# Prologue of a two-half chunked GRU kernel: order of bias spreading, bias difference and weight-sum preparation

A Trainium2 kernel in Tile, reviewed for correctness before it was run.

## The reference

~~~python
import numpy as np
import jax
import jax.numpy as jnp
def _softmax(x, axis=-1):
    return jax.nn.softmax(x, axis=axis)
def _gelu(x):
    return jax.nn.gelu(x, approximate=True)
def _silu(x):
    return jax.nn.silu(x)
def _sigmoid(x):
    return jax.nn.sigmoid(x)
def _layernorm(x, axis=-1, eps=1e-05):
    m = jnp.mean(x, axis=axis, keepdims=True)
    v = jnp.var(x, axis=axis, keepdims=True)
    return (x - m) / jnp.sqrt(v + eps)
def _scatter_add(tgt, idx, src, axis=0):
    return tgt.at[idx].add(src)
def _segment_sum(src, seg, n):
    return jax.ops.segment_sum(src, seg, n)
kernel_name = 'mk_cond_resid_d1_seqx_r2_fb1bed'
def setup_inputs(seed: int=0):
    np.random.seed(seed)
    _w = jnp.asarray
    def _rec_inputs():
        import jax
        import jax.numpy as jnp
        _rk = jax.random.key(seed)
        x = -0.000125 + 0.9999 * jax.random.normal(jax.random.fold_in(_rk, 1), (64, 128, 512), jnp.float32)
        _lenS = 128 - jax.random.randint(jax.random.fold_in(_rk, 7), (64,), 0, max(1, 128 // 4) + 1, jnp.int32)
        _lenS2 = 128 - jax.random.randint(jax.random.fold_in(_rk, 8), (64,), 0, max(1, 128 // 4) + 1, jnp.int32)
        cond_1024 = -0.00493535 + 1.00056 * jax.random.normal(jax.random.fold_in(_rk, 11), (64, 512), jnp.float32)
        return (x, cond_1024)
    x, cond_1024 = _rec_inputs()
    def _L0_cond_setup():
        import jax, jax.numpy as jnp
        import numpy as np
        INPUT_DIM = 512
        HIDDEN_DIM = 512
        CHUNK_SIZE = 4
        def _linear_params(key, fan_in, fan_out):
            kw, kb = jax.random.split(key)
            bound = 1.0 / np.sqrt(fan_in)
            W = jax.random.uniform(kw, (fan_in, fan_out), jnp.float32, -bound, bound)
            b = jax.random.uniform(kb, (fan_out,), jnp.float32, -bound, bound)
            return (W, b)
        def _gru_forward(x, h0, Wz, bz, Wr, br, Wh, bh, Wp, bp):
            B, T, D = x.shape
            t = jnp.arange(T)
            do_prop = ((t + 1) % CHUNK_SIZE == 0) & (t < T - 1)
            xs = jnp.transpose(x, (1, 0, 2))
            def step(h, inp):
                x_t, prop = inp
                comb = jnp.concatenate([x_t, h], axis=-1)
                z = jax.nn.sigmoid(comb @ Wz + bz)
                r = jax.nn.sigmoid(comb @ Wr + br)
                comb2 = jnp.concatenate([x_t, r * h], axis=-1)
                h_cand = jnp.tanh(comb2 @ Wh + bh)
                h_new = (1.0 - z) * h + z * h_cand
                h_next = jnp.where(prop, jnp.tanh(h_new @ Wp + bp), h_new)
                return (h_next, h_new)
            _, ys = jax.lax.scan(step, h0, (xs, do_prop))
            return jnp.transpose(ys, (1, 0, 2))
        key = jax.random.key(seed)
        ks = jax.random.split(key, 6)
        x = jax.random.normal(ks[0], (64, 256, INPUT_DIM), jnp.float32)
        h0 = jax.random.normal(ks[1], (64, HIDDEN_DIM), jnp.float32)
        Wz, bz = _linear_params(ks[2], INPUT_DIM + HIDDEN_DIM, HIDDEN_DIM)
        Wr, br = _linear_params(ks[3], INPUT_DIM + HIDDEN_DIM, HIDDEN_DIM)
        Wh, bh = _linear_params(ks[4], INPUT_DIM + HIDDEN_DIM, HIDDEN_DIM)
        Wp, bp = _linear_params(ks[5], HIDDEN_DIM, HIDDEN_DIM)
        return {'x': x, 'h0': h0, 'Wz': Wz, 'bz': bz, 'Wr': Wr, 'br': br, 'Wh': Wh, 'bh': bh, 'Wp': Wp, 'bp': bp}
    _L0_cond_all = _L0_cond_setup()
    _L0_cond_in = {k: v for k, v in _L0_cond_all.items() if k in ('Wz', 'bz', 'Wr', 'br', 'Wh', 'bh', 'Wp', 'bp')}
    del _L0_cond_all
    return {'x': x, 'cond_1024': cond_1024, 'L0_cond_Wz': _L0_cond_in['Wz'], 'L0_cond_bz': _L0_cond_in['bz'], 'L0_cond_Wr': _L0_cond_in['Wr'], 'L0_cond_br': _L0_cond_in['br'], 'L0_cond_Wh': _L0_cond_in['Wh'], 'L0_cond_bh': _L0_cond_in['bh'], 'L0_cond_Wp': _L0_cond_in['Wp'], 'L0_cond_bp': _L0_cond_in['bp']}
def reference(x, cond_1024, L0_cond_Wz, L0_cond_bz, L0_cond_Wr, L0_cond_br, L0_cond_Wh, L0_cond_bh, L0_cond_Wp, L0_cond_bp):
    import jax
    import jax.numpy as jnp
    def _L0_cond_ref(x, h0, Wz, bz, Wr, br, Wh, bh, Wp, bp):
        import jax, jax.numpy as jnp
        import numpy as np
        INPUT_DIM = 512
        HIDDEN_DIM = 512
        CHUNK_SIZE = 4
        def _linear_params(key, fan_in, fan_out):
            kw, kb = jax.random.split(key)
            bound = 1.0 / np.sqrt(fan_in)
            W = jax.random.uniform(kw, (fan_in, fan_out), jnp.float32, -bound, bound)
            b = jax.random.uniform(kb, (fan_out,), jnp.float32, -bound, bound)
            return (W, b)
        def _gru_forward(x, h0, Wz, bz, Wr, br, Wh, bh, Wp, bp):
            B, T, D = x.shape
            t = jnp.arange(T)
            do_prop = ((t + 1) % CHUNK_SIZE == 0) & (t < T - 1)
            xs = jnp.transpose(x, (1, 0, 2))
            def step(h, inp):
                x_t, prop = inp
                comb = jnp.concatenate([x_t, h], axis=-1)
                z = jax.nn.sigmoid(comb @ Wz + bz)
                r = jax.nn.sigmoid(comb @ Wr + br)
                comb2 = jnp.concatenate([x_t, r * h], axis=-1)
                h_cand = jnp.tanh(comb2 @ Wh + bh)
                h_new = (1.0 - z) * h + z * h_cand
                h_next = jnp.where(prop, jnp.tanh(h_new @ Wp + bp), h_new)
                return (h_next, h_new)
            _, ys = jax.lax.scan(step, h0, (xs, do_prop))
            return jnp.transpose(ys, (1, 0, 2))
        return _gru_forward(x, h0, Wz, bz, Wr, br, Wh, bh, Wp, bp)
    x = x + _L0_cond_ref(x, cond_1024, L0_cond_Wz, L0_cond_bz, L0_cond_Wr, L0_cond_br, L0_cond_Wh, L0_cond_bh, L0_cond_Wp, L0_cond_bp)
    return x
_drawn_inputs = setup_inputs
def setup_inputs(seed=0):
    import zlib
    import numpy as np
    out = dict(_drawn_inputs(seed))
    spreads = {}
    factors = {'L0_cond_bz': 28.431,
     'L0_cond_Wr': 23.515,
     'L0_cond_br': 64.0,
     'L0_cond_bh': 4.394,
     'L0_cond_bp': 7.723}
    for name, (base, spread) in spreads.items():
        noise = np.random.default_rng([zlib.crc32(name.encode()), seed]).standard_normal(out[name].shape)
        drawn = base * np.exp(spread * noise) if base else spread * noise
        out[name] = jnp.asarray(drawn.astype(out[name].dtype))
    for name, factor in factors.items():
        out[name] = (out[name] * factor).astype(out[name].dtype)
    return out
~~~

## The kernel before

This version read memory that it had not written, or went out of bounds:

~~~text
RuntimeError: Attempt to read data for sbuf tensor bias_x_92 (id: 18) accessed memory that's partially uninitialized
~~~

~~~python
from contextlib import ExitStack
import concourse.bass as bass
import concourse.tile as tile
from concourse import mybir
from concourse.bass import ts
from concourse.masks import make_identity
from concourse._compat import with_exitstack
F32 = mybir.dt.float32
BF16 = mybir.dt.bfloat16
U16 = mybir.dt.uint16
AF = mybir.ActivationFunctionType
ALU = mybir.AluOpType
PSUM = bass.MemoryType.PSUM
@with_exitstack
def kernel_body(
    ctx: ExitStack,
    tc: tile.TileContext,
    x: bass.AP,
    h0: bass.AP,
    Wz: bass.AP,
    bz: bass.AP,
    Wr: bass.AP,
    br: bass.AP,
    Wh: bass.AP,
    bh: bass.AP,
    Wp: bass.AP,
    bp: bass.AP,
    out: bass.AP,
):
    nc = tc.nc
    B, T, D = x.shape
    H = h0.shape[1]
    P = 128
    S = 2
    V = B // S
    NQ = P // V
    J = H // NQ
    C = 2
    K = D // P
    Q4 = 4
    CHUNK = 4
    FIRST = 2
    LAST = T // Q4 - 1
    R, Z, H_ = range(3)
    assert V * NQ == P and D == H and J == P and T % 8 == 0
    const = ctx.enter_context(tc.tile_pool(name="const", bufs=1))
    xrp = ctx.enter_context(tc.tile_pool(name="xr", bufs=2))
    one = ctx.enter_context(tc.tile_pool(name="one", bufs=1))
    xtp = ctx.enter_context(tc.tile_pool(name="xt", bufs=2))
    mbp = ctx.enter_context(tc.tile_pool(name="mb", bufs=3))
    two = ctx.enter_context(tc.tile_pool(name="two", bufs=2))
    ps_c = ctx.enter_context(tc.tile_pool(name="ps_c", bufs=1, space=PSUM))
    ctx.enter_context(tc.manual_schedule())
    zeros = one.tile([P, 4 * J], BF16, tag="cq", name="zeros")
    nc.vector.memset(zeros, 0.0)
    ones = const.tile([1, V], F32, name="ones")
    nc.gpsimd.memset(ones, 1.0)
    wx = const.tile([P, K, 3, H], F32, name="wx")
    wh = [const.tile([P, K, H], F32, name=f"wh_{i}") for i in range(3)]
    wp = const.tile([P, K, H], F32, name="wp")
    tw_all = const.tile([P, 3, S * NQ * 3 * J // 2], F32, name="tw")
    tw = {
        n: tw_all[:, n - 2].rearrange("p (a q g u) -> p a q g u", a=S, q=NQ, g=3) for n in (2, 3, 4)
    }
    d5 = const.tile([P, S, NQ, 3, J // 2], F32, name="d5")
    din = const.tile([P, 3, NQ, 3, J // 4], F32, name="din")
    tt = const.tile([P, 7, 3, NQ, 3, J // 4], F32, name="tt")
    gates_in = (Wr, Wz, Wh)
    bias_row = tt.rearrange("p a b c d e -> p (a b c d e)")[0:1, : 3 * H].rearrange(
        "p (i n) -> p i n", i=3
    )
    def part(q):
        return slice(q * V, (q + 1) * V)
    def load_x(tile_, t0, n, j=0, engs=(nc.sync, nc.sync)):
        for h in range(S):
            for q in (0, 2, 1, 3):
                engs[q // 2].dma_start(
                    out=tile_[part(q), j : j + n, h, :], in_=x[ts(h, V), t0 : t0 + n, ts(q, J)]
                )
    def load_w(wt, w, k0=0, k1=K, engs=(nc.sync, nc.sync)):
        for q in (0, 2, 1, 3):
            engs[q // 2].dma_start(
                out=wt[part(q), k0:k1, :],
                in_=w[q * P + k0 * V : q * P + k1 * V, :].rearrange("(k e) n -> e k n", e=V),
            )
    both_queues = (nc.sync, nc.scalar)
    xr = {}
    def new_xr(g):
        xr[g] = xrp.tile([P, Q4, S, J], F32, tag="xr", name=f"xr_{g}")
    def load_step(t, engs=both_queues):
        for q in (0, 2, 1, 3):
            engs[q // 2].dma_start(
                out=xr[0][part(q), t], in_=x[:, t, ts(q, J)].rearrange("(h b) u -> b h u", h=S)
            )
    def load_wx(i, k0, k1):
        nc.sync.dma_start(
            out=wx[:, k0:k1, i, :],
            in_=gates_in[i][:D].rearrange("(p k) n -> p k n", k=K)[:, k0:k1],
        )
    h_init = two.tile([P, S, J], F32, tag="h", name="h_init")
    bias_x = const.tile([P, C, S, 3, J // 2], F32, name="bias_x")
    bias_p = const.tile([P, S, J], F32, name="bias_p")
    new_xr(0)
    load_step(0)
    load_wx(R, 0, 2)
    load_step(1, (nc.scalar, nc.scalar))
    for i, b in enumerate((br, bh, bz)):
        nc.gpsimd.dma_start(out=bias_row[:, i, :], in_=b.rearrange("(o n) -> o n", o=1))
    load_wx(R, 2, K)
    dummy = const.tile([1, 1], F32, name="dummy")
    nc.scalar.activation(dummy, ones[:, 0:1], AF.Sigmoid)
    for i in (Z, H_):
        load_wx(i, 0, K)
    load_step(2, (nc.sync, nc.sync))
    held = const.tile([1, 1], F32, name="held")
    nc.gpsimd.tensor_copy(held, wx[0:1, 2, R, 0:1])
    for h in range(S):
        nc.gpsimd.dma_start(
            out=h_init[:, h, :],
            in_=h0[ts(h, V), :].rearrange("b (q j) -> q b j", q=NQ),
        )
    def load_wh(i):
        load_w(wh[i], gates_in[i][D:], engs=both_queues)
    xs = {}
    def load_xs(g):
        if g * Q4 < T:
            xs[g] = one.tile([P, Q4, S, J], F32, tag=f"xs{g % 2}", name=f"xs_{g}")
            load_x(xs[g], g * Q4, Q4)
    def later_loads():
        new_xr(1)
        load_x(xr[1], Q4, Q4)
        load_xs(2)
        load_w(wp, Wp)
        for q in range(NQ):
            nc.sync.dma_start(
                out=bias_p[part(q)],
                in_=bp.rearrange("(o d c j) -> c o d j", o=1, d=2, c=2)[q % 2].broadcast_to(
                    [V, S, J]
                ),
            )
    P_ = 3
    rec = [ps_c.tile([P, 2, 2, J], F32, name=f"rec_{n}") for n in ("0", "1", "z")]
    z = rec[2][:, 1]
    def gate_ps(i, h):
        return rec[2][:, 0] if i == Z else rec[h][:, 0 if i == R else 1]
    scratch = [ps_c.tile([P, 4 * J], F32, name=f"scratch_{n}") for n in "qraxy"]
    q_ps, r_ps, a_ps, *x_two = (
        s[:, : 3 * J].rearrange("p (m h v) -> p m h v", m=2, h=S) for s in scratch
    )
    q_bank, r_bank, a_bank, *x_banks = range(5)
    r_ = scratch[r_bank][:, 3 * J :]
    def quarters(v):
        return v.rearrange("p n (d c j) -> p c n d j", d=2, c=2)
    def spread(bank, rows, which):
        bank = bank.rearrange("p (i d j) -> p i d j", i=2, d=2)
        for h in range(S):
            for c in range(2):
                nc.tensor.matmul(
                    bank[part(2 * h + c), 0 : len(which)],
                    lhsT=ones,
                    rhs=quarters(bias_row[:, rows])[:, c],
                    start=True,
                    stop=True,
                )
        for j, i in enumerate(which):
            nc.scalar.copy(
                bias_x[:, :, :, i, :].rearrange("p n d u -> p d n u"),
                bank[:, j].rearrange("p d (n u) -> p d n u", n=C),
            )
    bias0 = bias_x[:, 0]
    bias_d = const.tile([P, S, 3, J // 2], F32, name="bias_d")
    def idle(n):
        for i in range(n):
            nc.tensor.matmul(
                rec[i // NQ % 3].rearrange("p a d n -> p (a d n)")[part(i % NQ)],
                lhsT=zeros[:, :V],
                rhs=zeros,
                start=True,
                stop=True,
            )
    def products(ps, h, left, rhs, start=False):
        for c in range(2):
            nc.tensor.matmul(
                ps[part(2 * h + c)],
                lhsT=left,
                rhs=rhs(c),
                start=start,
                stop=True,
                skip_group_check=True,
            )
    def gate(i, h, lT, w):
        for k in range(K):
            products(gate_ps(i, h), h, lT[:, h, ts(k, V)], lambda c: quarters(w)[:, c, k])
            yield S * J
    def product(ps, h, lT, w, k, start=False):
        c0, s0 = divmod(k, C)
        products(
            ps.rearrange("p (d j) -> p d j", d=2),
            h,
            lT[:, c0, s0 * B + h * V : s0 * B + (h + 1) * V],
            lambda c: quarters(w)[:, c, k],
            start,
        )
    def crossed(dst, h, i, func):
        for d in range(2):
            nc.scalar.activation(dst[ts(d, 2 * V)], gate_ps(i, h)[ts(h, 2 * V), d, :], func)
    def turn(dst, src):
        nc.vector.transpose(out=dst, in_=src)
    def new_T(tag, name):
        return two.tile([P, S, P], F32, tag=tag, name=name)
    xT = {}
    def join_x(g, i):
        if g * Q4 >= T:
            return
        if g not in xT:
            xT[g] = xtp.tile([P, Q4, C, P], F32, tag="xT", name=f"xT_{g}")
        src = xr[g] if g < FIRST else xs[g]
        nc.vector.transpose(
            out=xT[g][:, i].rearrange("p c (a h b) -> p h (c a) b", a=S, h=S),
            in_=src[:, i].rearrange("p h (e k) -> p h k e", k=K),
        )
    def outer(kb, nb, ka):
        return wx[:, kb * S + ka, :, :].rearrange("p g (q n u) -> p n q g u", q=NQ, n=C)[:, nb]
    OPERAND = {
        1: lambda ka: outer(0, 0, ka),
        2: lambda ka: outer(1, 0, ka),
        3: lambda ka: outer(1, 1, ka),
        4: lambda ka: tw[4][:, ka],
        5: lambda ka: d5[:, ka],
        6: lambda ka: tw[2][:, ka],
        7: lambda ka: tw[3][:, ka],
    }
    def inner(i, ka, na):
        return OPERAND[i](ka)[:, :, :, ts(na, J // 4)]
    def leftover(i):
        return din[:, i - 1] if i <= 3 else inner(i, 0, 1)
    def factor(i, j):
        return {
            1: lambda: inner(i, 0, 0),
            2: lambda: inner(i, 1, 0),
            3: lambda: inner(i, 1, 1),
            4: lambda: tt[:, i - 1, 2],
            5: lambda: leftover(i),
            6: lambda: tt[:, i - 1, 0],
            7: lambda: tt[:, i - 1, 1],
        }[j]()
    def sum_outer(n):
        for ka in range(S):
            if n == 3:
                nc.gpsimd.tensor_sub(tw[3][:, ka], outer(1, 1, ka), outer(0, 1, ka))
            elif n == 2:
                nc.gpsimd.tensor_add(tw[2][:, ka], tw[3][:, ka], outer(0, 0, ka))
            else:
                nc.gpsimd.tensor_sub(tw[4][:, ka], outer(1, 0, ka), tw[2][:, ka])
    def sum_outer_1(eng):
        for ka in range(S):
            eng.tensor_sub(d5[:, ka], outer(0, 1, ka), outer(0, 0, ka))
    def sum_inner(i, eng, gates=slice(0, 3)):
        def of(v):
            return v[:, :, gates]
        t = [of(tt[:, i - 1, n]) for n in range(3)]
        v = {ab: of(inner(i, *ab)) for ab in ((0, 0), (0, 1), (1, 0), (1, 1))}
        eng.tensor_sub(t[1], v[1, 1], v[0, 1])
        eng.tensor_add(t[0], t[1], v[0, 0])
        eng.tensor_sub(t[2], v[1, 0], t[0])
        eng.tensor_sub(of(leftover(i)), v[0, 1], v[0, 0])
    sx = {}
    def four(dst, top, low):
        half = B
        left, right = (lambda v: v[..., :half]), (lambda v: v[..., half:])
        nc.gpsimd.tensor_add(dst[0], left(low), right(low))
        nc.gpsimd.tensor_sub(dst[1], dst[0], left(top))
        nc.gpsimd.tensor_sub(dst[2], left(top), left(low))
        nc.gpsimd.tensor_sub(dst[3], right(top), dst[1])
    def sum_raw12(g):
        v = xT[g]
        sx[g, 12] = one.tile([P, 4, C, B], F32, tag="s12r", name=f"s12r_{g}")
        four([sx[g, 12][:, n] for n in range(4)], v[:, 0], v[:, 1])
    def sum_raw34(g):
        v = xT[g]
        sx[g, 34] = one.tile([P, 4, C, B], F32, tag="s73", name=f"s34r_{g}")
        four([sx[g, 34][:, n] for n in range(4)], v[:, 2], v[:, 3])
    def sum_raw4(g):
        v = xT[g]
        sx[g, 4] = one.tile([P, 4, B], F32, tag="s4r", name=f"s4r_{g}")
        four([sx[g, 4][:, n] for n in range(4)], v[:, 2, 1], v[:, 3, 1])
    def sum_s12(g):
        v = xT[g]
        o = sx[g, "o12"] = one.tile([P, 2, 2, P], F32, tag="o12", name=f"o12_{g}")
        nc.gpsimd.tensor_add(o[:, 0], v[:, 2:4, 0, :], v[:, 2:4, 1, :])
        nc.gpsimd.tensor_sub(o[:, 1], o[:, 0], v[:, 0:2, 0, :])
        s = sx[g, 56] = one.tile([P, 4, 2, B], F32, tag="s56", name=f"s56_{g}")
        four([s[:, n] for n in range(4)], o[:, :, 0], o[:, :, 1])
    def sum_s34(g):
        v = xT[g]
        o = sx[g, "o34"] = one.tile([P, 2, 2, P], F32, tag="o34", name=f"o34_{g}")
        nc.gpsimd.tensor_sub(o[:, 0], v[:, 0:2, 0, :], v[:, 2:4, 0, :])
        nc.gpsimd.tensor_sub(o[:, 1], v[:, 0:2, 1, :], sx[g, "o12"][:, 1])
        s = sx[g, 73] = one.tile([P, 4, 2, B], F32, tag="s73", name=f"s73_{g}")
        four([s[:, n] for n in range(4)], o[:, :, 0], o[:, :, 1])
    def lhs(g, i, j):
        if i in (1, 2):
            rows, s = (xT[g][:, 0, i - 1], xT[g][:, 1, i - 1]), lambda n: sx[g, 12][:, n, i - 1]
        elif i in (8, 9):
            rows, s = (xT[g][:, 2, i - 8], xT[g][:, 3, i - 8]), lambda n: sx[g, 34][:, n, i - 8]
        elif i == 4:
            rows, s = (xT[g][:, 2, 1], xT[g][:, 3, 1]), lambda n: sx[g, 4][:, n]
        else:
            key, tab, n0 = {
                5: ("o12", 56, 0), 6: ("o12", 56, 1), 7: ("o34", 73, 0), 3: ("o34", 73, 1)
            }[i]
            o = sx[g, key][:, n0]
            rows, s = (o[:, 0], o[:, 1]), lambda n: sx[g, tab][:, n, n0]
        if j in (1, 2):
            return rows[0][:, ts(j - 1, B)]
        if j == 4:
            return rows[1][:, ts(1, B)]
        return s({5: 0, 6: 1, 7: 2, 3: 3}[j])
    cp = {}
    G = {}
    def new_cp(q):
        if q not in cp:
            cp[q] = one.tile([P, C, 2, S, 3, J // 2], F32, tag=f"cp{q % 2}", name=f"cp_{q}")
            for b in range(2):
                G[2 * q + b] = cp[q][:, :, b]
    def seed(i, t, h):
        if t < T:
            rows = slice(None) if i == Z else ts(h, 2 * V)
            nc.scalar.copy(
                gate_ps(i, h)[rows].rearrange("p d (c n) -> p d c n", c=C),
                G[t][rows, :, :, i, :].rearrange("p c d n -> p d c n"),
            )
    queue = []
    place = [0, 0]
    reader = {}
    def put(units):
        for unit, cols, bank, end, read in units:
            queue.append((unit, cols, reader.get(bank, -1), end))
            for b in read:
                reader[b] = len(queue) - 1
    def fill(n, h):
        for _ in range(n):
            if place[h] == len(queue):
                return
            unit, cols, after, end = queue[place[h]]
            while h == 0 and after >= place[1]:
                yield 0
            unit(h)
            yield cols
            place[h] += 1
            if h == 1 and end is not None:
                end()
    def banks(t):
        first, second = scratch[:2] if t % 2 == 0 else scratch[2:4]
        return (first[:, : S * J], first[:, S * J :], second[:, : S * J])
    def add_bias(t, gates):
        new_cp(t // 2)
        for i in gates:
            nc.vector.tensor_add(
                G[t][:, :, :, i, :],
                banks(t)[i].rearrange("p (h c n) -> p c h n", h=S, c=C),
                bias_x[:, :, :, i, :],
            )
    def plain_unit(t, e, k, start, end=None, gates=()):
        g, i = divmod(t, Q4)
        bank = (q_bank, q_bank, r_bank) if t % 2 == 0 else (a_bank, a_bank, x_banks[0])
        return (
            lambda h: product(banks(t)[e], h, xT[g][:, i], wx[:, :, e, :], k, start and e != Z),
            S * J,
            bank[e],
            end,
            {bank[e] for e in gates},
        )
    def plain(t, gates=(R, Z, H_)):
        order = [(e, k) for e in gates for k in range(K)]
        if t == Q4 - 1:
            order = [(e, k) for k in range(K) for e in gates]
        return [
            plain_unit(
                t,
                e,
                k,
                k == 0,
                *((lambda: add_bias(t, gates), gates) if t > 1 and (e, k) == order[-1] else ()),
            )
            for e, k in order
        ]
    MB = {}
    TERMS = {8: ((8, 1),), 9: ((9, 2),), 10: ((1, 5), (2, 3)), 11: ((8, 5), (9, 3))}
    def terms(i):
        return TERMS.get(i, ((i, i),))
    def batch(n, ms):
        def runs(ps):
            return ps.rearrange("p m h (g u) -> p m (h g) u", g=3)
        def unit(h, ps, m, j, e, start):
            g, i = ms[m]
            x_, w_ = terms(i)[e]
            right = factor(w_, j)
            products(
                ps[:, m].rearrange("p d (g u) -> p d g u", g=3),
                h,
                lhs(g, x_, j)[:, ts(h, V)],
                lambda c: right[:, c::2],
                start and m == 0 and e == 0,
            )
        def units(ps, j, start):
            return [
                lambda h, m=m, e=e: unit(h, ps, m, j, e, start)
                for m, (_, i) in enumerate(ms)
                for e in range(len(terms(i)))
            ]
        nm = len(ms)
        what = f"{ms[0][0]}_{ms[0][1]}"
        def blocks(b, a):
            return MB[what][:, :nm, b].rearrange("p m h g (a u) -> p m a (h g) u", a=2)[:, :, a]
        def copied(tag, name, ps):
            c = one.tile([P, 2, S, 3 * J // 4], F32, tag=tag, name=f"{name}_{what}")
            nc.scalar.copy(c[:, :nm], ps[:, :nm])
            return c
        x_ps, x_bank = x_two[len(T2) % 2], x_banks[len(T2) % 2]
        T2[what] = q1 = q2 = None
        def end_x():
            MB[what] = mbp.tile([P, 2, 2, S, 3, J // 2], F32, tag="mb", name=f"mb_{what}")
            for m, (g, i) in enumerate(ms):
                M[g, i] = MB[what][:, m]
            T2[what] = copied("cx", "cx", x_ps)
        def end_q():
            nonlocal q1
            q1 = copied("cq", "cq", q_ps)
        def end_r():
            nc.vector.tensor_add(T2[what][:, :nm], r_ps[:, :nm], T2[what][:, :nm])
            nc.vector.tensor_add(blocks(0, 0), runs(a_ps[:, :nm]), runs(q1[:, :nm]))
        def end_q2():
            nonlocal q2
            q2 = copied("cq", "cq2", q_ps)
            nc.vector.tensor_add(blocks(1, 1), runs(q_ps[:, :nm]), runs(T2[what][:, :nm]))
        def end_r2():
            nc.vector.tensor_add(blocks(0, 1), runs(r_ps[:, :nm]), runs(q2[:, :nm]))
            nc.vector.tensor_add(blocks(1, 0), runs(x_ps[:, :nm]), runs(q2[:, :nm]))
        seq = []
        for ps, bank, j, start, end, read in (
            (a_ps, a_bank, 2, True, None, ()),
            (x_ps, x_bank, 7, True, end_x, (x_bank,)),
            (q_ps, q_bank, 1, True, end_q, (q_bank,)),
            (r_ps, r_bank, 5, True, end_r, (r_bank, a_bank)),
            (x_ps, x_bank, 4, False, None, ()),
            (q_ps, q_bank, 6, False, end_q2, (q_bank,)),
            (r_ps, r_bank, 3, False, end_r2, (r_bank, x_bank)),
        ):
            us = units(ps, j, start)
            seq += [(u, 3 * J // 2, bank, None, ()) for u in us[:-1]]
            seq.append((us[-1], 3 * J // 2, bank, end, read))
        return seq
    M = {}
    T2 = {}
    def batches(g):
        if g * Q4 >= T:
            return []
        ms = [(g, i) for i in (1, 2, 6, 5, 7, 3, 4)]
        if g + 1 < LAST:
            ms += [(g + 1, i) for i in (1, 6, 2, 5, 3, 7, 4)]
        else:
            ms.pop()
        return sum((batch((g, n), ms[2 * n : 2 * n + 2]) for n in range(7) if 2 * n < len(ms)), [])
    def flat(v):
        return v.rearrange("p b h g u -> p (b h g u)")
    def add(dst, a, b):
        nc.gpsimd.tensor_add(dst, a, b)
    def with_bias(g, i, v):
        m = M[g, i].rearrange("p b d g u -> p b (d g u)")
        v = v.rearrange("p d g u -> p (d g u)")
        nc.gpsimd.tensor_add(m, m, v.unsqueeze(1).to_broadcast([P, 2, 3 * J]))
    def c_block(g, a, nb):
        new_cp(2 * g + a)
        return flat(cp[2 * g + a][:, nb])
    def m_(g, i):
        return flat(M[g, i])
    def outer_1(g):
        with_bias(g, 1, bias0)
    def outer_c11(g):
        add(c_block(g, 0, 0), m_(g, 1), m_(g, 2))
    def outer_u1(g):
        add(m_(g, 6), m_(g, 6), m_(g, 1))
    def outer_5(g):
        with_bias(g, 5, bias_d)
        add(c_block(g, 0, 1), m_(g, 6), m_(g, 5))
    def outer_c12(g):
        add(c_block(g, 0, 1), c_block(g, 0, 1), m_(g, 3))
    def outer_u2(g):
        add(m_(g, 7), m_(g, 7), m_(g, 6))
    def outer_c22(g):
        add(c_block(g, 1, 1), m_(g, 7), m_(g, 5))
    def outer_c21(g):
        add(c_block(g, 1, 0), m_(g, 7), m_(g, 4))
    def pair_left(a, p1, p2, g=1):
        with_bias(g, p2, bias0)
        add(c_block(g, a, 0), m_(g, p1), m_(g, p2))
    def pair_right(a, p1, x_, g=1):
        with_bias(g, x_, bias_x[:, 1])
        add(c_block(g, a, 1), m_(g, p1), m_(g, x_))
    PLACES = (
        (1, 7, 6), (1, 7, 0), (6, 8, 0), (6, 8, 0), (1, 8, 5), (1, 7, 0), (6, 8, 0), (6, 6, 0),
    )
    HEAD = {0: (4, 6, 0), 1: (8, 6, 0), 2: (16, 12, 0), 3: (8, 6, 8), 4: (6, 8, 0)}
    TAIL = {
        T - 10: (5, 9, 0), T - 9: (1, 7, 5), T - 8: (1, 7, 0), T - 7: (1, 5, 0), T - 6: (0, 5, 0),
        T - 5: (0, 4, 3), T - 4: (0, 5, 0), T - 3: (0, 4, 0), T - 2: (0, 4, 0), T - 1: (0, 0, 0),
    }
    def both(n):
        for _ in range(n):
            for h in range(S):
                for _ in fill(1, h):
                    pass
    def now(units):
        put(units)
        both(len(units))
    first = {i: [plain(t, (i,)) for t in range(2)] for i in (R, Z, H_)}
    idle(48)
    join_x(0, 0)
    now(first[R][0])
    join_x(0, 1)
    now(first[R][1])
    now(first[Z][0])
    for i in (1, 2):
        sum_inner(i, nc.vector, slice(0, 2))
    spread(scratch[3], slice(0, 2), (R, H_))
    nc.gpsimd.tensor_sub(bias_d, bias_x[:, 1], bias0)
    load_wh(R)
    now(first[Z][1])
    for t in range(2):
        add_bias(t, (R,))
    for h in range(S):
        seed(R, 0, h)
    spread(scratch[4], slice(2, 3), (Z,))
    load_step(3, (nc.scalar, nc.scalar))
    for t in range(2):
        add_bias(t, (Z,))
    seed(Z, 0, 0)
    hT = new_T("hT", "hT_init")
    for h in range(S):
        turn(hT[:, h, :], h_init[:, h, :])
    load_wh(Z)
    join_x(0, 2)
    for i in (1, 2):
        sum_inner(i, nc.vector, slice(2, 3))
    now(sum(first[H_], []))
    for t in range(2):
        add_bias(t, (H_,))
    join_x(0, 3)
    sum_outer_1(nc.vector)
    nc.gpsimd.tensor_copy(held, d5[0:1, 1, 0, 0, 0:1])
    for i in (3, 5):
        sum_inner(i, nc.gpsimd)
    sum_outer(3)
    load_wh(H_)
    later_loads()
    put(plain(2, (R, Z)) + plain(3) + plain(2, (H_,)))
    both(6)
    state = {0: (h_init, hT)}
    made = {}
    def shared(t, name, new):
        if (t, name) not in made:
            made[t, name] = new()
        return made[t, name]
    def new_two(name, t):
        return shared(t, name, lambda: two.tile([P, S, J], F32, tag=name, name=f"{name}_{t}"))
    def new_turned(tag, name, t):
        return shared(t, name, lambda: new_T(tag, f"{name}_{t}"))
    def begin(t):
        u = (t - 3) % 8
        even = FIRST + 2 * ((t - 3) // 8)
        if t == 1:
            put(batch((1, 0), [(1, 1), (1, 2)]))
        elif t == 2:
            put(batch((1, 1), [(1, 10), (1, 11)]) + batch((1, 2), [(1, 8), (1, 9)]))
        elif t == 3:
            put(batches(FIRST))
        elif u == 7:
            put(batches(even + 2))
        if t == T - 10:
            put(
                batch((LAST, 0), [(LAST - 1, 4), (LAST, 1)])
                + batch((LAST, 1), [(LAST, 2), (LAST, 10)])
                + plain(T - 1, (R,))[:2]
                + plain(T - 2)
                + plain(T - 1, (R,))[2:]
                + plain(T - 1, (H_,))
                + plain(T - 1, (Z,))
            )
    def behind_r(t, duo, u):
        odd = FIRST + 2 * duo + 1
        if t == 2:
            pair_left(0, 1, 2)
        elif t == 3:
            pair_right(0, 1, 10)
            sum_inner(7, nc.gpsimd)
        if t == 4:
            sum_inner(4, nc.gpsimd)
        if u == 0 and duo >= 1 and odd - 2 < LAST:
            outer_u2(odd - 2)
    def join(t, duo, u, n):
        even, odd = FIRST + 2 * duo, FIRST + 2 * duo + 1
        if t == 1:
            join_x(1, 2 + n)
        elif t == 2:
            join_x(2, n)
        elif t == 4:
            join_x(3, 2 * n)
            join_x(3, 2 * n + 1)
        elif n == 0:
            if duo >= 0 and u in (5, 6):
                join_x(even + 2, u - 5)
            elif duo >= 0 and u == 7:
                join_x(even + 2, 2)
                join_x(even + 2, 3)
            elif duo >= 1 and u == 1:
                join_x(odd, 0)
                join_x(odd, 1)
            elif duo >= 1 and u in (2, 3):
                join_x(odd, u)
    def behind_step(t, duo, u, h_new):
        g, j = divmod(t, Q4)
        even, odd = FIRST + 2 * duo, FIRST + 2 * duo + 1
        if t == T - 7:
            pair_left(0, 1, 2, LAST)
            pair_right(0, 1, 10, LAST)
        if t == 0:
            sum_outer(2)
            sum_outer(4)
        if t == 3:
            pair_left(1, 8, 9)
            pair_right(1, 8, 11)
        if duo >= 0:
            if u == 0 and duo >= 1 and odd - 2 < LAST:
                outer_c22(odd - 2)
                outer_c21(odd - 2)
            if even * Q4 < T:
                if u == 0:
                    sum_s34(even)
                elif u == 1:
                    outer_1(even)
                    outer_c11(even)
                    sum_raw12(odd)
                elif u == 2:
                    outer_u1(even)
                    outer_5(even)
                    sum_raw4(even)
                elif u == 3:
                    outer_c12(even)
                    outer_u2(even)
                    outer_c22(even)
                    if odd < LAST:
                        sum_s12(odd)
                elif u == 4:
                    if odd < LAST:
                        sum_s34(odd)
                    outer_c21(even)
                    if odd < LAST:
                        outer_1(odd)
                elif u == 5 and odd < LAST:
                    sum_raw4(odd)
                elif u == 6 and odd < LAST:
                    outer_u1(odd)
                    outer_c11(odd)
                elif u == 7 and odd < LAST:
                    outer_5(odd)
                    outer_c12(odd)
        if duo >= -1 and (even + 2) * Q4 < T:
            if t == 2 or (u == 6 and duo >= 0):
                sum_raw12(even + 2)
            if u == 7:
                sum_s12(even + 2)
        if t < T - 1:
            nc.gpsimd.tensor_add(xr[g][:, j], xr[g][:, j], h_new)
        n = 0
        if t >= T - CHUNK:
            n = 3 if t == T - 2 else 0
        elif j == Q4 - 1:
            n = 4
        if n:
            for h in range(S):
                for q in range(NQ):
                    nc.sync.dma_start(
                        out=out[ts(h, V), t - n + 1 : t + 1, ts(q, J)],
                        in_=xr[g][part(q), j - n + 1 : j + 1, h, :],
                    )
        if j == 1 and g >= 1 and (g + 1) * Q4 < T:
            new_xr(g + 1)
            load_x(xr[g + 1], (g + 1) * Q4, Q4)
        if t in (1, 2):
            load_xs(t + 2)
        if duo >= 0:
            if u == 3:
                load_xs(odd + 2)
            elif u == 7:
                load_xs(even + 4)
    def half(h):
        for t in range(T):
            g, j = divmod(t, Q4)
            prop = j == CHUNK - 1 and t < T - 1
            last = t == T - 1
            duo, u = divmod(t - 3, 8)
            places = HEAD.get(t) or TAIL.get(t) or PLACES[u]
            if h == 0:
                begin(t)
            h_old, hT = state[t]
            yield from gate(R, h, hT, wh[R])
            if h == 1:
                behind_r(t, duo, u)
            rh, rhT = new_two("rh", t), new_turned("rhT", "rhT", t)
            crossed(r_, h, R, AF.Sigmoid)
            nc.vector.tensor_mul(rh[:, h, :], r_, h_old[:, h, :])
            turn(rhT[:, h, :], rh[:, h, :])
            if t not in (3, T - 5):
                seed(R, t + 1, h)
            if last or t == 0:
                seed(H_, t, h)
            if h == 1:
                join(t, duo, u, 0)
            if t == 0:
                yield from fill(2 * K, h)
            yield from gate(Z, h, hT, wh[Z])
            keep = new_two("keep", t)
            if h == 1:
                for i in range(S):
                    crossed(z[:, i, :], i, Z, AF.Sigmoid)
                nc.vector.scalar_tensor_tensor(
                    out=keep, in0=z, scalar=1.0, in1=h_old, op0=ALU.subtract, op1=ALU.mult
                )
                join(t, duo, u, 1)
                if t == 1:
                    sum_raw34(1)
                    sum_inner(6, nc.gpsimd)
                if last:
                    nc.gpsimd.tensor_sub(xr[g][:, j], xr[g][:, j], keep)
                if t == 0:
                    join_x(1, 0)
                    join_x(1, 1)
                    sum_raw12(1)
                if t == 2:
                    for n in range(2, 4):
                        join_x(2, n)
            yield from fill(places[0], h)
            yield from gate(H_, h, rhT, wh[H_])
            h_new = new_two("h", t)
            cand = new_two("c", t)
            crossed(cand[:, h, :], h, H_, AF.Tanh)
            c = z[:, h, :]
            nc.vector.tensor_mul(c, cand[:, h, :], c)
            if last:
                o = xr[g][:, j, h, :]
                nc.vector.tensor_add(o, c, o)
                (nc.sync, nc.scalar)[h].dma_start(
                    out=out[ts(h, V), t, :].rearrange("b (q n) -> q b n", q=NQ), in_=o
                )
                return
            hT = new_turned("hT", "hT", t)
            nc.vector.tensor_sub(h_new[:, h, :], c, keep[:, h, :])
            turn(hT[:, h, :], h_new[:, h, :])
            if prop:
                nc.scalar.copy(gate_ps(P_, h)[ts(h, 2 * V)], bias_p[ts(h, 2 * V)])
            elif t < T - 2:
                seed(H_, t + 1, h)
            if h == 1 and t != T - 2:
                seed(Z, t + 1, 0)
            state[t + 1] = h_new, hT
            yield from fill(places[1], h)
            if h == 1 and t == T - 2:
                seed(Z, t + 1, 0)
            if prop:
                yield from gate(P_, h, hT, wp)
                h_next = new_two("hprop", t)
                hT = new_turned("hT", "hpT", t)
                crossed(h_next[:, h, :], h, P_, AF.Tanh)
                turn(hT[:, h, :], h_next[:, h, :])
                if t in (3, T - 5):
                    seed(R, t + 1, h)
                seed(H_, t + 1, h)
                state[t + 1] = h_next, hT
                yield from fill(places[2], h)
            if h == 1:
                behind_step(t, duo, u, h_new)
    LAG = 700
    halves = [half(0), half(1)]
    at = [0, LAG]
    live = [True, True]
    while any(live):
        h = 0 if live[0] and (not live[1] or at[0] <= at[1]) else 1
        cost = next(halves[h], None)
        if cost is None:
            live[h] = False
        elif cost == 0:
            at[1] += next(halves[1], 0)
        else:
            at[h] += cost
_INS = [
    "x",
    "cond_1024",
    "L0_cond_Wz",
    "L0_cond_bz",
    "L0_cond_Wr",
    "L0_cond_br",
    "L0_cond_Wh",
    "L0_cond_bh",
    "L0_cond_Wp",
    "L0_cond_bp",
]
_OUTS = [((64, 128, 512), "float32")]
def kernel(**inputs):
    import numpy as _np
    import concourse.bacc as _bacc
    import concourse.tile as _tile
    from concourse import mybir as _mybir
    from concourse.bass_utils import run_bass_kernel_spmd as _run
    nc = _bacc.Bacc("TRN2", target_bir_lowering=False, num_devices=1)
    arrays, args = {}, []
    for name in _INS:
        a = _np.ascontiguousarray(inputs[name])
        arrays[f"in_{name}_dram"] = a
        args.append(nc.dram_tensor(f"in_{name}_dram", a.shape, _mybir.dt.from_np(a.dtype), kind="ExternalInput").ap())
    for i, (shape, dtype) in enumerate(_OUTS):
        dt = _mybir.dt.from_np(_np.dtype(dtype))
        args.append(nc.dram_tensor(f"out_{i}_dram", shape, dt, kind="ExternalOutput").ap())
    with _tile.TileContext(nc) as tc:
        kernel_body(tc, *args)
    r = _run(nc, [arrays], core_ids=[0])
    got = tuple(r.results[0][f"out_{i}_dram"] for i in range(len(_OUTS)))
    return got[0]
~~~

## The change

The kernel runs a 128-step GRU in two batch halves that fill each other's waits, and computes the input products of later steps in Strassen-like batches. The three gate biases are loaded as rows into one partition, spread over all partitions by one-row matmuls with `ones`, and copied into `bias_x`. This version computes `bias_d`, the difference of the two column halves of `bias_x`, after the second `spread`, so that gates R, H and Z are all in place when GpSimd reads them. The rest of the prologue keeps its order, with Vector preparing inner weight sums while the PE works on the first steps.

~~~diff
--- before.py
+++ after.py
@@ -523,16 +523,16 @@
     now(first[Z][0])
     for i in (1, 2):
         sum_inner(i, nc.vector, slice(0, 2))
     spread(scratch[3], slice(0, 2), (R, H_))
-    nc.gpsimd.tensor_sub(bias_d, bias_x[:, 1], bias0)
     load_wh(R)
     now(first[Z][1])
     for t in range(2):
         add_bias(t, (R,))
     for h in range(S):
         seed(R, 0, h)
     spread(scratch[4], slice(2, 3), (Z,))
+    nc.gpsimd.tensor_sub(bias_d, bias_x[:, 1], bias0)
     load_step(3, (nc.scalar, nc.scalar))
     for t in range(2):
         add_bias(t, (Z,))
     seed(Z, 0, 0)
~~~

## The check

The check is the build for the chip, then a run in the instruction-level simulator with its race detector on. The run must end, and the outputs must be finite and agree with the reference within bounds. The ways it can end:

A. it passes
B. a data race: two accesses to the same memory (SBUF, PSUM or DRAM) that nothing orders, a PSUM bank conflict among them
C. a semaphore race: a wait that different increments can meet, or an increment or clear that is not ordered with a wait and can change what the wait sees
D. deadlock or hang: instructions wait on each other for ever, whether the build finds the cycle, the simulator stops, or the run times out
E. NaN or inf turns up in an output or on the way
F. wrong values: finite, but they differ from the reference by more than the check allows
G. a read of memory that was never written or still holds another tile's data, or an access out of bounds
H. the build refuses the kernel: no space, an operand or instruction that the hardware rules do not allow, or a check of the builder such as low-precision accumulation
I. the chip stops the program with an error

## The review, before the run

**The moved instruction.** `spread(scratch[3], slice(0, 2), (R, H_))` fills gate slots 0 and 2 of `bias_x`. `spread(scratch[4], slice(2, 3), (Z,))` fills slot 1. Each loops over `part(2 * h + c)`, which covers all four quadrants, and each ScalarE copy, one per gate in `which`, covers both `C` halves. After the second call every byte of `bias_x` is written, so `bias_d` reads initialised data. No other GpSimd instruction lies between the old and new positions, so the queue order is unchanged. Tile orders the read behind the ScalarE copies. The reported read is cured.

**Source of the spread.** `bias_row` is not a buffer of its own. It is `tt...[0:1, : 3 * H]`, the first 1536 floats of `tt` on partition 0. `tt` is `[P, 7, 3, NQ, 3, J // 4]`, so one `tt[:, i - 1, n]` has 4·3·32 = 384 floats and one `i` has 1152. The bias rows therefore lie over all of `tt[:, 0]` and over `tt[:, 1, 0]`.

The writers of that region are the three GpSimd DMAs and then `sum_inner(i, nc.vector, slice(0, 2))` for `i` in (1, 2). `sum_inner` writes `t = [of(tt[:, i - 1, n]) for n in range(3)]` on all partitions, partition 0 included. Both calls stand before `spread(scratch[3], ...)` in the code. The flat offsets written are n·384 + q·96 + 0..63. Of the 16 runs of 96 floats under the three bias rows, 64 floats in each are replaced: 1024 of 1536 values.

Tile preserves program order here: the Vector write follows the DMA, and the matmul read follows the Vector write. Nothing races and nothing is unwritten. Both `spread` calls simply read weight sums in place of two thirds of `br`, `bh` and `bz`. The later `sum_inner(i, nc.vector, slice(2, 3))` comes after both spreads and does no harm to them.

**Size of the error.** `Wr` is uniform within ±1/32 and scaled by 23.5, so about ±0.73. The sum `v11 - v01 + v00` has a deviation near 0.7 for gate R and near 0.03 for Z. The true `br` spans ±2 and the true `bh` about ±0.14. Preactivations are thus wrong by roughly 0.5 to 1 in most columns. `add_bias` and `with_bias` carry that into every step, so the error appears from step 0. Sigmoid and tanh keep everything finite.

**Other places, checked:**
- PSUM: three `rec` and five `scratch` tiles make exactly eight banks. `idle(48)` sets the bits of every `rec` bank and quadrant before `seed` plus `start=False` gates.
- `plain` lets Z use `start=False` in a bank that R has already cleared in the same quadrants; R is issued first for t = 0 and t = 1.
- `scratch[3]` is read by the copies of `spread` before the H products of t = 1 start there with `start=True`.
- `zeros` shares tag `cq`; its readers in `idle` precede the first `copied("cq", ...)`.
- `tw[3]`, `tw[2]`, `tw[4]` are formed in that order. The in-place `leftover` for i ≥ 4 runs after the outer sums that need the operand.
- The `h` and `hT` tags have two slots each.
- The earlier version built and reached simulation. Moving this one GpSimd instruction adds no cycle here: it passes no other on its queue, the copies it waits for stand before it in the code, and `bias_d` and `bias_x` share no slot with another tile.

**Least trust:** the `sum_inner(..., slice(0, 2))` loop ahead of the first `spread`, because `bias_row` aliases `tt`. No later line reloads the biases.

The remaining risk is a different uninitialised read or race further on, since the earlier run stopped in the prologue.

A 2%, B 2%, C 1%, D 1%, E 1%, F 89%, G 3%, H 1%, I 0%

Forecast: F

## The result

The version gave wrong values.

~~~text
output 0 (64, 128, 512): relative error 2.509e-01 (under 2e-2 is asked for); farthest at (28, 0, 55): -2.110537052154541 for -0.4851793050765991
~~~

## The repair

A later version passed the same check. Against the failing version:

~~~diff
--- before.py
+++ after.py
@@ -66,9 +66,7 @@
     din = const.tile([P, 3, NQ, 3, J // 4], F32, name="din")
     tt = const.tile([P, 7, 3, NQ, 3, J // 4], F32, name="tt")
     gates_in = (Wr, Wz, Wh)
-    bias_row = tt.rearrange("p a b c d e -> p (a b c d e)")[0:1, : 3 * H].rearrange(
-        "p (i n) -> p i n", i=3
-    )
+    bias_row = tw_all.rearrange("p a b -> p (a b)")[0:1, : 3 * H].rearrange("p (i n) -> p i n", i=3)
     def part(q):
         return slice(q * V, (q + 1) * V)
     def load_x(tile_, t0, n, j=0, engs=(nc.sync, nc.sync)):
@@ -111,7 +109,8 @@
     nc.scalar.activation(dummy, ones[:, 0:1], AF.Sigmoid)
     for i in (Z, H_):
         load_wx(i, 0, K)
-    load_step(2, (nc.sync, nc.sync))
+    for t in (2, 3):
+        load_step(t, (nc.sync, nc.sync))
     held = const.tile([1, 1], F32, name="held")
     nc.gpsimd.tensor_copy(held, wx[0:1, 2, R, 0:1])
     for h in range(S):
@@ -532,15 +531,15 @@
         seed(R, 0, h)
     spread(scratch[4], slice(2, 3), (Z,))
     nc.gpsimd.tensor_sub(bias_d, bias_x[:, 1], bias0)
-    load_step(3, (nc.scalar, nc.scalar))
+    load_wh(Z)
     for t in range(2):
         add_bias(t, (Z,))
     seed(Z, 0, 0)
+    load_wh(H_)
+    join_x(0, 2)
     hT = new_T("hT", "hT_init")
     for h in range(S):
         turn(hT[:, h, :], h_init[:, h, :])
-    load_wh(Z)
-    join_x(0, 2)
     for i in (1, 2):
         sum_inner(i, nc.vector, slice(2, 3))
     now(sum(first[H_], []))
@@ -552,7 +551,6 @@
     for i in (3, 5):
         sum_inner(i, nc.gpsimd)
     sum_outer(3)
-    load_wh(H_)
     later_loads()
     put(plain(2, (R, Z)) + plain(3) + plain(2, (H_,)))
     both(6)
~~~

## Which parts matter

Each of these was run through the same check:

- only the part of the repair at lines 69 to 71 (from `bias_row = tt.rearrange("p a b c d e -> p (a b c d e)")[0:1, : 3 * H].`) of the failing version: passed the check
- only the part of the repair at lines 114 to 114 (from `load_step(2, (nc.sync, nc.sync))`) of the failing version: gave wrong values, as before
- only the part of the repair at lines 535 to 535 (from `load_step(3, (nc.scalar, nc.scalar))`) of the failing version: read memory that it had not written, or went out of bounds ("RuntimeError: Attempt to read data for sbuf tensor xr_0_94 (id: 20) accessed memory that's uninitialized")
- only the part of the repair at lines 539 to 539 (from `hT = new_T("hT", "hT_init")`) of the failing version: gave wrong values, as before
- only the part of the repair at lines 542 to 543 (from `load_wh(Z)`) of the failing version: was refused by the build ("  line 822, in kernel: with _tile.TileContext(nc) as tc:")
- only the part of the repair at lines 555 to 555 (from `load_wh(H_)`) of the failing version: was refused by the build ("  line 823, in kernel: with _tile.TileContext(nc) as tc:")

## Why

**The fault.** The bias rows share memory with the weight sums, and the sums are written after the biases are loaded and before they are read. `bias_row` is the view `tt.rearrange("p a b c d e -> p (a b c d e)")[0:1, : 3 * H]`, that is, floats 0 to 1535 of `tt` on partition 0. The three loads in `for i, b in enumerate((br, bh, bz))` put `br` at 0, `bh` at 512 and `bz` at 1024.

One `tt[:, i - 1, n]` holds 4·3·32 = 384 floats, so one `i` takes 1152. The bias rows therefore cover the three sums of `i` = 1 and the first sum of `i` = 2.

**The order of events:**
1. The DMAs write the three bias rows.
2. `sum_inner(i, nc.vector, slice(0, 2))` runs for `i` in (1, 2). It writes floats 0 to 63 of every group of 96 in those sums, on all partitions. Of the 16 groups under the bias rows, 1024 of 1536 floats are replaced.
3. `spread(scratch[3], slice(0, 2), (R, H_))` and `spread(scratch[4], slice(2, 3), (Z,))` read what is now there and copy it into `bias_x`.

Every access is ordered and every byte has been written. No race and no unwritten read is reported, and the values stay finite.

**The reported element.** Output (28, 0, 55) belongs to step 0, column 55.
- Its `br` value lies at float 55. That float now holds an element of a Z sum, built from weights within ±1/32, where `br` spans ±2.
- Its `bz` value lies at 1079 = 11·96 + 23. That float now holds an element of an R sum, built from weights within ±0.73.
- Its `bh` value lies at 567 = 5·96 + 87 and survives.

Both the update and the reset gate are therefore wrong at the first step, which fits the message. The value -2.11 itself was not recomputed.

**Relation to the change.** Moving `bias_d` behind the second `spread` did end the unwritten read of `bias_x`. The overlap with `tt` was already in the earlier version, whose run stopped before any output could be compared.

**The repair.** Lines 69 to 71 alone pass the check. They put `bias_row` on the first 1536 floats of `tw_all`. One `n` of `tw_all` holds 2·4·3·64 = 1536 floats, so the rows fill exactly `tw[2]`. Its first other writer is `sum_outer(2)`, called in `behind_step` at `t == 0`, after both spreads. This is a cure: the biases are read before anything replaces them.

The rest moves loads and one `join_x` to other places, and puts the load of step 3 on the sync queue.
- The part at line 114 alone and the part at line 539 alone still gave wrong values.
- The part at line 535 alone drops the only load of step 3, and the run then read `xr_0_94` unwritten.
- The deletions at 542 to 543 and at 555 alone were refused by the build. Each leaves one `wh` tile with no load, and the first also drops `join_x(0, 2)`. The printed line does not state the reason, so that link is an inference.

These parts belong together as moves, and the cure of the wrong values does not need them, since lines 69 to 71 alone pass.

Moving the first `sum_inner` loop behind both `spread` calls should also cure the fault, since it removes step 2 from between the load and the read. Not run.

## On a chip

Yes: the chip would compute with the same wrong biases, because the overwrite comes from the order in which the program writes and reads `tt`, and not from timing or from a rule of the checker. This rests on the code; no chip run is shown.

## The review in hindsight

The review was right on the letter and on the cause. The deciding step was to treat `bias_row` as a view of `tt` and ask who else writes those floats before `spread` reads them. It worked out the extents (384 per sum, 1152 per `i`, 1024 of 1536 replaced) and noted that no later line reloads the biases. Its choice of the `sum_inner(..., slice(0, 2))` loop as the place of least trust agrees with the run in which moving `bias_row` alone passed.

Its error estimate is loose. "Preactivations are thus wrong by roughly 0.5 to 1 in most columns" does not hold where a `bh` value, at most about 0.14, is replaced by a Z sum with a deviation near 0.03; there the error is about 0.1. This does not touch the forecast, since the `br` and `bz` errors suffice.

## What to carry to other kernels

When a buffer is a view of another tile, list every writer of that tile between the view's load and its last read, and compute the overlap in elements on the shared partitions. An ordered overwrite of initialised memory raised no race and no unwritten read here; only the comparison with the reference caught it. After curing an unwritten read, check that the values read are still the intended ones, because the earlier stop can hide a second fault. When scratch must be shared, look for a host whose first other write is ordered after the last read, as with `tw[2]` in the repair.
